# Output phase: destination of the early Sqrt on ScalarE, and order of the three counting matmuls in the routing bank

A Trainium2 kernel in raw Bass, reviewed for correctness before it was run.

## The reference

~~~python
import numpy as np
import jax
import jax.numpy as jnp
def _softmax(x, axis=-1):
    return jax.nn.softmax(x, axis=axis)
def _gelu(x):
    return jax.nn.gelu(x, approximate=True)
def _silu(x):
    return jax.nn.silu(x)
def _sigmoid(x):
    return jax.nn.sigmoid(x)
def _layernorm(x, axis=-1, eps=1e-05):
    m = jnp.mean(x, axis=axis, keepdims=True)
    v = jnp.var(x, axis=axis, keepdims=True)
    return (x - m) / jnp.sqrt(v + eps)
def _scatter_add(tgt, idx, src, axis=0):
    return tgt.at[idx].add(src)
def _segment_sum(src, seg, n):
    return jax.ops.segment_sum(src, seg, n)
kernel_name = 'mk_conv_attn_hybrid_d2_conv_nchw512_r2_44bffa'
def setup_inputs(seed: int=0):
    np.random.seed(seed)
    _w = jnp.asarray
    def _rec_inputs():
        import jax
        import jax.numpy as jnp
        _gk = jax.random.key(seed)
        x = 7.22e-05 + 1 * jax.random.normal(jax.random.fold_in(_gk, 1), (4, 256, 32, 32), jnp.float32)
        return x
    x = _rec_inputs()
    def _L0_conv_setup():
        import jax, jax.numpy as jnp
        import numpy as np
        C = 256
        C8 = C // 8
        key = jax.random.key(seed)
        kx, kq, kk, kv = jax.random.split(key, 4)
        x = jax.random.normal(kx, (4, C, 32, 32), dtype=jnp.float32)
        wq = jax.random.normal(kq, (C8, C), dtype=jnp.float32) * (1.0 / np.sqrt(C))
        wk = jax.random.normal(kk, (C8, C), dtype=jnp.float32) * (1.0 / np.sqrt(C))
        wv = jax.random.normal(kv, (C, C), dtype=jnp.float32) * (1.0 / np.sqrt(C))
        gamma = jnp.full((1,), 0.1, dtype=jnp.float32)
        return {'x': x, 'wq': wq, 'wk': wk, 'wv': wv, 'gamma': gamma}
    _L0_conv_all = _L0_conv_setup()
    _L0_conv_in = {k: v for k, v in _L0_conv_all.items() if k in ('wq', 'wk', 'wv', 'gamma')}
    del _L0_conv_all
    def _L1_attn_setup():
        import jax, jax.numpy as jnp
        import numpy as np
        NUM_GROUPS = 32
        NUM_HEADS = 8
        EPS = 1e-05
        key = jax.random.key(seed)
        ks = jax.random.split(key, 4)
        B, N, C = (4, 1024, 256)
        s = 0.02
        return {'x': jax.random.normal(ks[0], (B, N, C), jnp.float32), 'gn_scale': jnp.ones((C,), jnp.float32), 'gn_bias': jnp.zeros((C,), jnp.float32), 'w_qkv': jax.random.normal(ks[1], (C, 3 * C), jnp.float32) * s, 'b_qkv': jnp.zeros((3 * C,), jnp.float32), 'w_proj': jax.random.normal(ks[2], (C, C), jnp.float32) * s, 'b_proj': jnp.zeros((C,), jnp.float32)}
    _L1_attn_all = _L1_attn_setup()
    _L1_attn_in = {k: v for k, v in _L1_attn_all.items() if k in ('gn_scale', 'gn_bias', 'w_qkv', 'b_qkv', 'w_proj', 'b_proj')}
    del _L1_attn_all
    def _L1_ffn_setup():
        import jax, jax.numpy as jnp
        import numpy as np
        E, D, H = (8, 256, 1024)
        B, N = (8, 256)
        key = jax.random.key(seed)
        ks = jax.random.split(key, 4)
        def init(k, shape, fan_in):
            return jax.random.normal(k, shape, jnp.float32) * (1.0 / np.sqrt(fan_in))
        return {'x': jax.random.normal(ks[0], (B, N, D), jnp.float32), 'Wr': init(ks[1], (D, E), D), 'br': jnp.zeros((E,), jnp.float32), 'W1': init(ks[2], (E, D, H), D), 'b1': jnp.zeros((E, H), jnp.float32), 'W2': init(ks[3], (E, H, D), H), 'b2': jnp.zeros((E, D), jnp.float32)}
    _L1_ffn_all = _L1_ffn_setup()
    _L1_ffn_in = {k: v for k, v in _L1_ffn_all.items() if k in ('Wr', 'br', 'W1', 'b1', 'W2', 'b2')}
    del _L1_ffn_all
    return {'x': x, 'L0_conv_wq': _L0_conv_in['wq'], 'L0_conv_wk': _L0_conv_in['wk'], 'L0_conv_wv': _L0_conv_in['wv'], 'L0_conv_gamma': _L0_conv_in['gamma'], 'L1_attn_gn_scale': _L1_attn_in['gn_scale'], 'L1_attn_gn_bias': _L1_attn_in['gn_bias'], 'L1_attn_w_qkv': _L1_attn_in['w_qkv'], 'L1_attn_b_qkv': _L1_attn_in['b_qkv'], 'L1_attn_w_proj': _L1_attn_in['w_proj'], 'L1_attn_b_proj': _L1_attn_in['b_proj'], 'L1_ffn_Wr': _L1_ffn_in['Wr'], 'L1_ffn_br': _L1_ffn_in['br'], 'L1_ffn_W1': _L1_ffn_in['W1'], 'L1_ffn_b1': _L1_ffn_in['b1'], 'L1_ffn_W2': _L1_ffn_in['W2'], 'L1_ffn_b2': _L1_ffn_in['b2']}
def reference(x, L0_conv_wq, L0_conv_wk, L0_conv_wv, L0_conv_gamma, L1_attn_gn_scale, L1_attn_gn_bias, L1_attn_w_qkv, L1_attn_b_qkv, L1_attn_w_proj, L1_attn_b_proj, L1_ffn_Wr, L1_ffn_br, L1_ffn_W1, L1_ffn_b1, L1_ffn_W2, L1_ffn_b2):
    import jax
    import jax.numpy as jnp
    def _L0_conv_ref(x, wq, wk, wv, gamma):
        import jax, jax.numpy as jnp
        import numpy as np
        C = 256
        C8 = C // 8
        b, c, h, w = x.shape
        hw = h * w
        xf = x.reshape(b, c, hw)
        q = jnp.einsum('oc,bcn->bno', wq, xf)
        k = jnp.einsum('oc,bcn->bon', wk, xf)
        v = jnp.einsum('oc,bcn->bon', wv, xf)
        scores = jnp.einsum('bio,boj->bij', q, k)
        attn = jax.nn.softmax(scores, axis=1)
        feats = jnp.einsum('bci,bij->bcj', v, attn)
        feats = feats.reshape(b, c, h, w)
        return gamma * feats + x
    def _L1_attn_ref(x, gn_scale, gn_bias, w_qkv, b_qkv, w_proj, b_proj):
        import jax, jax.numpy as jnp
        import numpy as np
        NUM_GROUPS = 32
        NUM_HEADS = 8
        EPS = 1e-05
        B, N, C = x.shape
        G = NUM_GROUPS
        H = NUM_HEADS
        d = C // H
        xg = x.reshape(B, N, G, C // G)
        mean = xg.mean(axis=(1, 3), keepdims=True)
        var = xg.var(axis=(1, 3), keepdims=True)
        h = ((xg - mean) * jax.lax.rsqrt(var + EPS)).reshape(B, N, C)
        h = h * gn_scale + gn_bias
        qkv = h @ w_qkv + b_qkv
        qkv = qkv.reshape(B, N, H, 3, d)
        q, k, v = (qkv[..., 0, :], qkv[..., 1, :], qkv[..., 2, :])
        scores = jnp.einsum('bnhd,bmhd->bhnm', q, k) * (1.0 / np.sqrt(d)).astype(x.dtype)
        attn = jax.nn.softmax(scores, axis=-1)
        vals = jnp.einsum('bhnm,bmhd->bnhd', attn, v).reshape(B, N, C)
        out = vals @ w_proj + b_proj
        return out + x
    def _L1_ffn_ref(x, Wr, br, W1, b1, W2, b2):
        import jax, jax.numpy as jnp
        import numpy as np
        E, D, H = (8, 256, 1024)
        B, N = (8, 256)
        b, n, d = x.shape
        xt = x.reshape(-1, d)
        route_prob = jax.nn.softmax(xt.astype(jnp.float32) @ Wr + br, axis=-1)
        routes = jnp.argmax(route_prob, axis=-1)
        p_max = jnp.max(route_prob, axis=-1)
        def expert_step(acc, inp):
            w1, bb1, w2, bb2, e = inp
            h = jax.nn.gelu(xt @ w1 + bb1, approximate=False)
            y = h @ w2 + bb2
            return (acc + y * (routes == e)[:, None].astype(y.dtype), None)
        out, _ = jax.lax.scan(expert_step, jnp.zeros_like(xt), (W1, b1, W2, b2, jnp.arange(E)))
        out = out * (p_max / jax.lax.stop_gradient(p_max))[:, None]
        return out.reshape(b, n, d)
    def _gn(v, G=32, eps=1e-05):
        B_, C_, H_, W_ = v.shape
        g = v.reshape(B_, G, C_ // G, H_, W_)
        m = jnp.mean(g, axis=(2, 3, 4), keepdims=True)
        s = jnp.var(g, axis=(2, 3, 4), keepdims=True)
        return ((g - m) / jnp.sqrt(s + eps)).reshape(v.shape)
    def _ln_c(v, eps=1e-06):
        m = jnp.mean(v, axis=1, keepdims=True)
        s = jnp.var(v, axis=1, keepdims=True)
        return (v - m) / jnp.sqrt(s + eps)
    def _ln_t(v, eps=1e-05):
        m = jnp.mean(v, axis=-1, keepdims=True)
        s = jnp.var(v, axis=-1, keepdims=True)
        return (v - m) / jnp.sqrt(s + eps)
    def _to_tokens(v):
        B_, C_, H_, W_ = v.shape
        return v.reshape(B_, C_, H_ * W_).transpose(0, 2, 1)
    def _from_tokens(t, like):
        B_, C_, H_, W_ = like.shape
        return t.transpose(0, 2, 1).reshape(B_, C_, H_, W_)
    x = _L0_conv_ref(x, L0_conv_wq, L0_conv_wk, L0_conv_wv, L0_conv_gamma)
    t = _to_tokens(x)
    t = t + _L1_attn_ref(_ln_t(t), L1_attn_gn_scale, L1_attn_gn_bias, L1_attn_w_qkv, L1_attn_b_qkv, L1_attn_w_proj, L1_attn_b_proj)
    t = t + _L1_ffn_ref(_ln_t(t), L1_ffn_Wr, L1_ffn_br, L1_ffn_W1, L1_ffn_b1, L1_ffn_W2, L1_ffn_b2)
    x = _from_tokens(t, x)
    return x
_drawn_inputs = setup_inputs
def setup_inputs(seed=0):
    import zlib
    import numpy as np
    out = dict(_drawn_inputs(seed))
    spreads = {'L1_attn_gn_scale': (1.0, 0.6),
     'L1_attn_gn_bias': (0.0, 0.277),
     'L1_attn_b_qkv': (0.0, 0.1),
     'L1_attn_b_proj': (0.0, 0.1),
     'L1_ffn_br': (0.0, 0.1),
     'L1_ffn_b1': (0.0, 0.1),
     'L1_ffn_b2': (0.0, 0.1)}
    factors = {'L1_attn_w_qkv': 2.874}
    for name, (base, spread) in spreads.items():
        noise = np.random.default_rng([zlib.crc32(name.encode()), seed]).standard_normal(out[name].shape)
        drawn = base * np.exp(spread * noise) if base else spread * noise
        out[name] = jnp.asarray(drawn.astype(out[name].dtype))
    for name, factor in factors.items():
        out[name] = (out[name] * factor).astype(out[name].dtype)
    return out
~~~

## The kernel before

This version failed with a data race:

~~~text
RaceCondition: Single-core race (core 0)
WRITE(c_std) without proper synchronization with prior op WRITE(c_std) which is Activation instruction #413, but this WRITE is only synchronized with Activation instructions through #412.
Prior Instruction I-5495 : ACT Activation wait:S[c_v_set]>=1 out=[dt.float32@c_std_set:[[8, 128], [1, 1]]] in=[dt.float32@c_eps_set:[[1, 128], [1, 1]], 0, 1, 0] func=ActivationFunctionType.Sqrt 
Current Instruction I-5502 : ACT Activation wait:S[c_v_moments]>=1 out=[dt.float32@c_std_set:[[8, 128], [1, 8]]] in=[dt.float32@c_mv_set+1:[[16, 128], [2, 8]], dt.float32@c_eps_set:[[1, 128], [1, 1]], 1, 0] func=ActivationFunctionType.Sqrt  update:S[c_a_std]++1
~~~

Parts that the change does not touch are left out, as marked.

~~~python
from contextlib import ExitStack
import numpy as np
import concourse.bass as bass
from concourse import mybir
F32 = mybir.dt.float32
F32R = mybir.dt.float32r
I32 = mybir.dt.int32
ALU = mybir.AluOpType
ACT = mybir.ActivationFunctionType
AX = mybir.AxisListType
P = 128
B, C, N = 4, 256, 1024
CT = C // P
NB = N // P
HALF = 512
D = 32
NH = C // D
HG = P // D
GROUPS = 32
E, H = 8, 1024
KC = H // P
TB = B * NB
TILES = TB + E - 1
REGION = TB * P + P
QUARTER = N // 4
ADDED = 6
STACK = 3 * D
ROWS = STACK + 2
LN_EPS, GN_EPS = 1e-5, 1e-5
SCALE = float(1.0 / np.sqrt(D))
RSQRT_SEED = float(0x5F3759DF)
# ... lines 32 to 55 left out
class Phase:
    def __init__(self, nc, ctx, tag):
        self.nc, self.ctx, self.tag = nc, ctx, tag
    def sb(self, name, shape, dt=F32):
        return self.ctx.enter_context(self.nc.sbuf_tensor(self.tag + name, shape, dt))
    def ps(self, name, shape):
        return self.ctx.enter_context(self.nc.psum_tensor(self.tag + name, shape, F32))
    def sems(self, *names):
        got = [self.ctx.enter_context(self.nc.semaphore(self.tag + n)) for n in names]
# ... lines 65 to 95 left out
SLOTS = HG
LEAD = 2 * NB - 2
EARLY = 2
STACK_DMAS = 7
class Heads:
# ... lines 101 to 112 left out
    def sb(self, name, shape, dt=F32):
        return self.memory.enter_context(self.nc.sbuf_tensor("s_" + name, shape, dt, side="right"))
# ... lines 115 to 120 left out
    def load(self, sp, io, t, j):
# ... lines 122 to 127 left out
        sp.dma_start(self.vh[s][:, :, :],
                     io["v_scr"][:, bass.ds(h, 1)].rearrange("p o (j d) -> p (o j) d", d=D)).then_inc(self.stack_in[s], 16)
    def maxima(self, pe, ps_m, g, s, nb, first=False):
        n_st, m_st = self.stk[s]
        for half in range(2):
            if not first:
                pe.wait_ge(self.v_max, 2 * g + half - 1)
            self.nc.tensor.matmul(ps_m[:, half, :], n_st[0:STACK, nb * P:(nb + 1) * P],
                                  m_st[0:STACK, half * HALF:(half + 1) * HALF], start=True, stop=True).then_inc(self.pe_max, 1)
    def block_max(self, dve, ps_m, g, k, nb):
        for half in range(2):
            dve.wait_ge(self.pe_max, 2 * g + half + 1)
            self.nc.vector.tensor_reduce(self.nmax[k][:, nb, half:half + 1], ps_m[:, half, :], AX.X, ALU.max,
                                         negate=True).then_inc(self.v_max, 1)
    def least(self, dve, t, j, first=False):
        h, nm = SLOTS * t + j, self.nmax[j % 2]
        dve.wait_ge(self.v_max, 2 * NB * (h + 1))
# ... lines 145 to 147 left out
    def max_turn(self, pe, dst, ident, t, j):
        pe.wait_ge(self.v_mh, SLOTS * t + j + 1)
        self.nc.tensor.transpose(dst[0:NB, 0:P], self.nmaxes[:, :], ident[:, :]).then_inc(self.pe_maxt, 1)
    def row_hi(self, act, src, t, j, first=False):
        act.wait_ge(self.pe_maxt, SLOTS * t + j + 1)
        if not first:
# ... lines 154 to 163 left out
def conv_phase(nc, io, keep, hd):
    with ExitStack() as ctx:
# ... lines 166 to 210 left out
        PIECES = 4
        HEAD_BLOCKS = (2, 2, 2, 2, 2, 1, 1, 1, 1)
# ... lines 213 to 223 left out
        with nc.Block() as block:
# ... lines 225 to 311 left out
            def _(act):
# ... lines 313 to 336 left out
                def heads_in(b):
# ... lines 338 to 346 left out
                    for it in range(4):
                        if b == B - 1 and it == 3:
                            hd.row_hi(act, ps_v[:, 0, :], 0, 0, first=True)
                        act.wait_ge(pe_qk1, 4 * b + it + 1)
                        if b or it >= 2:
# ... lines 352 to 372 left out
            def _(pe):
# ... lines 374 to 401 left out
                def maxima(b, nb):
# ... lines 403 to 405 left out
                    for half in range(2):
                        if b + nb:
                            pe.wait_ge(v_max, 2 * (b * NB + nb) + half - 1)
                        nc.tensor.matmul(ps_m[:, half, :], n_st[0:STACK, nb * P:(nb + 1) * P],
                                         m_st[0:STACK, half * HALF:(half + 1) * HALF], start=True, stop=True).then_inc(pe_max, 1)
                def max_turn(b):
                    pe.wait_ge(v_split, b + 1)
# ... lines 413 to 417 left out
                def scores(b, m):
# ... lines 419 to 427 left out
                    for half in range(2):
                        last = nc.tensor.matmul(ps_e[m % 2][:, half, :], m_st[:, m * P:(m + 1) * P],
                                                n_st[:, half * HALF:(half + 1) * HALF], start=True, stop=True)
                    last.then_inc(pe_exp, 1)
                def outputs(b, j):
# ... lines 433 to 443 left out
                def norms(b, part):
# ... lines 445 to 448 left out
                    else:
# ... lines 450 to 453 left out
                        pe.wait_ge(*((v_gst, 2 * b + 2), (v_gdev, b + 1))[part - 1])
                        nc.tensor.matmul(sums, gmat[:, :], (mvc[:, :, 0], gw[:, :])[part - 1], start=True, stop=True).then_inc(pe_gn, 1)
                        pe.wait_ge(v_sums, 2 * b + part)
                def heads_qk(b, it):
# ... lines 458 to 531 left out
            def _(dve):
# ... lines 533 to 542 left out
                def block_max(b, nb):
                    for half in range(2):
                        dve.wait_ge(pe_max, 2 * (b * NB + nb) + half + 1)
                        nc.vector.tensor_reduce(nmax[b % 2][:, nb, half:half + 1], ps_m[:, half, :], AX.X, ALU.max,
                                                negate=True).then_inc(v_max, 1)
                def split_max(b):
                    dve.wait_ge(v_max, 2 * (b * NB + NB))
# ... lines 550 to 660 left out
                for i, (part, n) in enumerate(last_image):
                    part(B - 1, n)
                    first = sum(HEAD_BLOCKS[:i])
                    for g in range(first, first + HEAD_BLOCKS[i]):
# ... lines 665 to 667 left out
                        if g == NB - 1:
                            hd.least(dve, 0, 0, first=True)
                    if (part, n) == (heads_qk, 2):
                        hd.row_lo(dve, ps_v[:, 0, :], 0, 0)
def head_phase(nc, io, keep, sems, hd):
    with ExitStack() as ctx:
        ph = Phase(nc, ctx, "h_")
        sb, ps, sem = ph.sb, ph.ps, ph.sems
        HEADS = B * NH
# ... lines 677 to 693 left out
        consts = [(keep["w_pr"][:, :, :], io["w_pr"].rearrange("(t p) m -> p t m", p=P)),
                  (keep["w_rt"][:, :, :], io["w_rt"].rearrange("(t p) m -> p t m", p=P)),
                  (keep["b_rt"][:, :], io["b_rt"].partition_broadcast(P)),
                  (keep["prior"][:, 0, :], io["region"])]
        consts += [(keep[n][:, :], io[n]) for n in ("token_id", "not_before", "allones", "expert_rev")]
        assert len(consts) == OUTPUT_CONSTS
        def stream(eng, head):
            head(0, 0, first=True)
            with eng.Fori(0, HEADS // SLOTS - 1) as t:
                for j in range(1, SLOTS + 1):
# ... lines 704 to 706 left out
        with nc.Block() as block:
            @block.sync
            def _(sp):
                sp.dma_start(ones[:, :], io["allones"][:, 0:D]).then_inc(ones_in, 16)
                def head(t, j, first=False, left=SLOTS):
                    h = SLOTS * t + j
                    if left >= 1:
# ... lines 714 to 734 left out
            def _(pool):
# ... lines 736 to 742 left out
                pool.dma_start(io["t_scr"][B * N:B * N + P, :], padding[:, 0:C]).then_inc(sems["zeroed"], 16)
                def head(t, j, first=False, left=SLOTS):
                    if not left:
                        return
# ... lines 747 to 758 left out
            def _(act):
                def outputs(t, j):
# ... lines 761 to 763 left out
                    nc.scalar.activation(osum[:, :], ps_o[j % 2][:, :], ACT.Copy).then_inc(a_o, 1)
                def head(t, j, first=False, left=SLOTS):
                    h = SLOTS * t + j
                    for m in range(NB):
# ... lines 768 to 785 left out
            def _(pe):
                nc.tensor.transpose(ps_o[1][:, 0:P], ident[:, :], ident[:, :]).then_inc(pe_ot, 1)
                nc.tensor.transpose(ps_o[1][:, 0:P], ident[:, :], ident[:, :]).then_inc(pe_sum, 1)
                def scores(s, m):
                    n_st, m_st = stk[s]
                    for half in range(2):
                        last = nc.tensor.matmul(ps_e[m % 2][:, half, :], m_st[:, m * P:(m + 1) * P],
                                                n_st[:, half * HALF:(half + 1) * HALF], start=True, stop=True)
                    last.then_inc(pe_exp, 1)
                def outputs(t, j):
# ... lines 796 to 799 left out
                def values(j, m):
# ... lines 801 to 803 left out
                    if m < ADDED:
                        mm.then_inc(pe_pv, 1)
                def sums(j, e, done, last=False):
                    for q in range(4):
                        mm = nc.tensor.matmul(ps_o[j % 2][q * D:(q + 1) * D, QUARTER:2 * QUARTER], ones[:, :],
                                              e[:, q * QUARTER:(q + 1) * QUARTER], start=False, stop=last, skip_group_check=True)
                    mm.then_inc(done, 1)
                def tail(j):
# ... lines 812 to 828 left out
                def all_sums(t, j):
                    pe.wait_ge(g_add, (ADDED - 1) * (SLOTS * t + j + 1))
                    sums(j, added[j % 2], pe_sum, last=True)
                def head(t, j, first=False, left=SLOTS):
                    h = SLOTS * t + j
                    def step_scores(i):
# ... lines 835 to 882 left out
            def _(dve):
                nc.vector.memset(rc8[0][:, :, :], 0.0).then_inc(v_norm, 1)
                def norm(t, j):
# ... lines 886 to 891 left out
                    nc.vector.tensor_tensor(vals_t[:, bass.ds(t, 1), :, j * D:(j + 1) * D].rearrange("p o (q a) d -> p (o q) a d", a=2),
                                            turned[:, 0, :, :, :],
                                            rc8[j % 2][:, :, :].rearrange("p q (a o) -> p q a o", o=1).to_broadcast([P, 4, 2, D]),
                                            ALU.mult).then_inc(v_norm, 1)
                def head(t, j, first=False, left=SLOTS):
                    h = SLOTS * t + j
                    for i in range(NB):
# ... lines 899 to 911 left out
TABLE_CONSTS = (("expert_no", [P, E]), ("region", [P, E]), ("steps128", [P, TB]), ("tile_no", [P, TILES]))
READY_IMAGES = 2
READY = READY_IMAGES * NB - (E - 1)
SCANNED = 1
class Schedule:
    def __init__(self, nc, ctx):
        def sb(name, shape, dt=F32):
            return ctx.enter_context(nc.sbuf_tensor("tab_" + name, shape, dt))
        self.nc = nc
        self.v_step, self.v_experts, self.v_start = (ctx.enter_context(nc.semaphore(n)) for n in
# ... lines 922 to 957 left out
        tiled, tiled2, end = self.tiled[:, 0:n, :], self.tiled2[:, 0:n, :], self.end
        texp, start, tile_no = self.texp[:, first:first + n], self.start[:, first:first + n], keep["tile_no"][:, 0:n]
        c = SCANNED
        step(vec.tensor_tensor(end[:, :], base[c][:, :], ntile[:, :], ALU.add))
        step(vec.tensor_tensor(tiled, over_e(tile_no), over_t(end[:, :]), ALU.is_ge))
        step(vec.tensor_reduce(texp, tiled, AX.X, ALU.add))
        step(vec.tensor_scalar(texp, texp, float(E - 1), None, ALU.min))
        vec.tensor_copy(self.texp_i[:, first:first + n], texp).then_inc(self.v_experts, 1)
        step(vec.tensor_tensor(tiled, over_e(tile_no), over_t(base[c][:, :]), ALU.subtract))
        step(vec.tensor_scalar(end[:, :], ntile[:, :], -1.0, 0.0, ALU.add, ALU.max))
        step(vec.tensor_tensor(tiled2, tiled, over_t(end[:, :]), ALU.min))
        step(vec.scalar_tensor_tensor(tiled, tiled2, float(P), over_t(rows[:, :]), ALU.mult, ALU.add))
        step(vec.tensor_tensor(tiled2, over_e(texp), over_t(keep["expert_no"][:, :]), ALU.is_equal))
        step(vec.tensor_tensor(tiled, tiled, tiled2, ALU.mult))
        step(vec.tensor_reduce(start, tiled, AX.X, ALU.add))
        vec.tensor_copy(self.start_i[:, first:first + n], start).then_inc(self.v_start, 1)
    def early(self, dve, keep, have):
        self.tiles_of(dve, self.full, have, keep, full=True)
        self.scan(dve, self.full)
        self.place(dve, self.full, keep["region"], keep, 0, READY)
        step, vec = self.stepped(dve), self.nc.vector
        step(vec.tensor_scalar(self.used[:, :], self.base[SCANNED][:, :], -1.0, float(READY), ALU.mult, ALU.add))
        step(vec.tensor_scalar(self.used[:, :], self.used[:, :], 0.0, None, ALU.max))
        step(vec.tensor_tensor(self.used[:, :], self.used[:, :], self.full[:, :], ALU.min))
    def late(self, dve, keep, have, part):
        if part:
            self.place(dve, self.ntile, self.rows, keep, READY, TILES - READY)
            return
        self.tiles_of(dve, self.ntile, have, keep, full=False)
        step, vec = self.stepped(dve), self.nc.vector
        step(vec.tensor_tensor(self.ntile[:, :], self.ntile[:, :], self.used[:, :], ALU.subtract))
        step(vec.scalar_tensor_tensor(self.rows[:, :], self.used[:, :], float(P), keep["region"][:, :], ALU.mult, ALU.add))
        self.scan(dve, self.ntile)
OUTPUT_CONSTS = 8
def rows_out(pool, io, keep, sems, b, which=range(NB)):
    done = sems["last_scattered" if b == B - 1 else "ready_scattered" if b < READY_IMAGES else "scattered"]
    for i in (b * NB + j for j in which):
        pool.indirect_dma_start(io["xs_scr"][:, :], bass.IndirectOffsetOnAxis(ap=keep["pos"][:, i:i + 1], axis=0),
                                keep["lnt"][:, i, :], None).then_inc(done, 16)
def first_weights(keep):
    both = keep["lnt"][:, :, :].rearrange("p t c -> p (t c)")
    return [both[:, k * CT * H:(k + 1) * CT * H].rearrange("p (t h) -> p t h", h=H) for k in range(2)]
def output_phase(nc, io, keep, sems):
    with ExitStack() as ctx:
        ph = Phase(nc, ctx, "c_")
        sb, ps, sem = ph.sb, ph.ps, ph.sems
        ident, b_rt, w_pr, w_rt, vals_t, lnt = (keep[n] for n in ("ident", "b_rt", "w_pr", "w_rt", "vals_t", "lnt"))
        token_id, not_before, allones, expert_rev = (keep[n] for n in ("token_id", "not_before", "allones", "expert_rev"))
        logits = sb("logits", [P, NB, E])
        onehot, work, work2 = sb("onehot", [P, E, NB]), sb("work", [P, NB, E]), sb("work2", [P, NB, E])
        within, counted = sb("within", [P, E, NB]), sb("counted", [P, E, NB])
        place, chosen = sb("place", [P, E, NB]), sb("chosen", [P, E, NB])
        std, eps = sb("std", [P, NB]), sb("eps", [P, 1])
        top, pos_f = sb("top", [P, NB]), sb("pos_f", [P, NB])
        pos, prior = keep["pos"], keep["prior"]
        vals_c, l2_c, lg = keep["vals_c"], sb("l2_c", [P, CT, N]), sb("lg", [P, QUARTER])
        keep["res2"], keep["res3"] = sb("res2", [P, NB, C]), sb("res3", [P, NB, C])
        res = [keep[f"res{b}"] for b in range(B)]
        bst, mv = sb("bst", [P, NB, 6]), sb("mv", [P, NB, 2])
        pause = sb("pause", [P, 1])
        var, tmp = sb("var", [P, NB]), sb("tmp", [P, NB])
        rstd, shift = [sb(f"rstd{k}", [P, NB]) for k in range(2)], [sb(f"shift{k}", [P, NB]) for k in range(2)]
        ps_v = [keep[f"ps_v{k}"] for k in range(2)]
        ps_l = [ps(f"ps_l{k}", [P, HALF]) for k in range(2)]
        ps_r = ps("ps_r", [P, HALF])
        ps_k = ps("ps_k", [P, 2, E, NB])
        t_stored, g_ids = sem("t_stored", "g_ids")
        v_onehot, pe_count = sem("v_onehot", "pe_count")
        consts_in, res_in = sems["consts_in"], [sems[f"res_in{b}"] for b in range(B)]
        pe_vt, pe_pr, a_vt = sems["pe_vt"], sems["pe_pr"], sems["a_vt"]
        pe_l2t, pe_rt, pe_rtt = sem("pe_l2t", "pe_rt", "pe_rtt")
        a_ln, a_l2t, a_rt = sem("a_ln", "a_l2t", "a_rt")
        v_step, v_res1, v_shift, v_rt = sem("v_step", "v_res1", "v_shift", "v_rt")
        v_moments, a_std, v_prior, v_set = sem("v_moments", "a_std", "v_prior", "v_set")
        all_consts = 16 * OUTPUT_CONSTS
        with nc.Block() as block:
            @block.sync
            def _(sp):
                for b in range(2, B):
                    res_load(sp, io, keep, sems, b)
                for b in range(B):
                    sp.wait_ge(v_res1, 2 * b + 2)
                    sp.dma_start(io["t_scr"][b * N:(b + 1) * N, :].rearrange("(j p) c -> p j c", p=P), res[b][:, :, :]).then_inc(t_stored, 16)
                    if b == 1:
                        sp.wait_ge(t_stored, 32)
                        sp.wait_ge(a_ln, 2)
                        sp.dma_start(keep["res0"][:, :, :], io["b2"].partition_broadcast(P)).then_inc(sems["bias_in"], 16)
                table = keep["schedule"]
                sp.wait_ge(sems["ready_scattered"], 16 * READY_IMAGES * NB)
                sp.wait_ge(table.v_experts, 1)
                for k, w1 in enumerate(first_weights(keep)):
                    e = sp.value_load(table.texp_i[0:1, k:k + 1], min_val=0, max_val=E - 1)
                    sp.dma_start(w1, io["w1"][bass.ds(e, 1)].rearrange("o (t p) m -> p (o t) m", p=P)).then_inc(sems[f"w1_in{k}"], 16)
                sp.wait_ge(table.v_start, 1)
                for k in range(2):
                    row = sp.value_load(table.start_i[0:1, k:k + 1], min_val=0, max_val=E * REGION - P)
                    if k:
                        sp.wait_ge(sems["xs_in"], 16)
                    sp.dma_start(keep["xs"][k][:, :], io["xs_scr"][bass.ds(row, P), :]).then_inc(sems["xs_in"], 16)
                sp.wait_ge(t_stored, 16 * B)
            @block.gpsimd
            def _(pool):
                pool.wait_ge(consts_in, all_consts)
                nc.gpsimd.tensor_copy(lnt[:, :, C].bitcast(I32), token_id[:, :]).then_inc(g_ids, 1)
                pool.wait_ge(g_ids, 1)
                for b in range(B - 1):
                    pool.wait_ge(sems["v_pos"], b + 1)
                    rows_out(pool, io, keep, sems, b)
            @block.scalar
            def _(act):
                def values(b, t):
                    act.wait_ge(pe_vt, CT * b + t + 1)
                    if b and t == 0:
                        act.wait_ge(pe_pr, 2 * b)
                    nc.scalar.activation(vals_c[:, t, :], flat(ps_v[t]), ACT.Copy).then_inc(a_vt, 1)
                def normed(b):
                    act.wait_ge(v_moments, b + 1)
                    nc.scalar.activation(std[:, :], mv[:, :, 1], ACT.Sqrt, bias=eps[:, 0:1]).then_inc(a_std, 1)
                    act.wait_ge(v_shift, b + 1)
                    for half in range(2):
                        for j in range(4 * half, 4 * half + 4):
                            last = nc.scalar.activation(lnt[:, b * NB + j, 0:C], res[b][:, j, :], ACT.Identity,
                                                        scale=rstd[b % 2][:, j:j + 1], bias=shift[b % 2][:, j:j + 1])
                        last.then_inc(a_ln, 1)
                def channels(b, half):
                    if b and half == 0:
                        act.wait_ge(pe_rt, b)
                    for t in range(CT):
                        act.wait_ge(pe_l2t, CT * (2 * b + half) + t + 1)
                        nc.scalar.activation(l2_c[:, t, half * HALF:(half + 1) * HALF], ps_l[t][:, :], ACT.Copy).then_inc(a_l2t, 1)
                def routed(b):
                    act.wait_ge(pe_rt, b + 1)
                    if b:
                        act.wait_ge(pe_rtt, b)
                    nc.scalar.activation(lg[:, :], ps_r[:, 0:QUARTER], ACT.Copy).then_inc(a_rt, 1)
                act.wait_ge(v_set, 1)
                nc.scalar.activation(std[:, 0:1], eps[:, :], ACT.Sqrt)
                for t in range(CT):
                    values(1, t)
                for b in range(B):
                    normed(b)
                    for half in range(2):
                        channels(b, half)
                    if b + 2 < B:
                        values(b + 2, 0)
                    routed(b)
                    if b + 2 < B:
                        values(b + 2, 1)
            @block.tensor
            def _(pe):
                pe.wait_ge(consts_in, all_consts)
                def turn_vals(b, t):
                    pe.wait_ge(v_res1, CT * (b - 1) + t + 1)
                    turn(nc, ps_v[t], lambda j: vals_t[:, CT * b + t, j, :], ident).then_inc(pe_vt, 1)
                def project(b, q):
                    pe.wait_ge(a_vt, CT * b + CT)
                    by_token(nc, ps_v[q], vals_c, w_pr, q).then_inc(pe_pr, 1)
                def turn_norm(b, half):
                    n = 2 * b + half
                    pe.wait_ge(a_ln, n + 1)
                    for t in range(CT):
                        if n:
                            pe.wait_ge(a_l2t, 2 * n + t - 1)
                        for j in range(4):
                            last = nc.tensor.transpose(ps_l[t][:, j * P:(j + 1) * P],
                                                       lnt[:, b * NB + 4 * half + j, t * P:(t + 1) * P], ident[:, :])
                        last.then_inc(pe_l2t, 1)
                def route(b):
                    if b:
                        pe.wait_ge(v_rt, b)
                    pe.wait_ge(a_l2t, 2 * CT * (b + 1))
                    for t in range(CT):
                        for q in range(4):
                            last = nc.tensor.matmul(ps_r[q * D:(q + 1) * D, 0:QUARTER], w_rt[:, t, :],
                                                    l2_c[:, t, q * QUARTER:(q + 1) * QUARTER], start=(t == 0), stop=(t == CT - 1))
                    last.then_inc(pe_rt, 1)
                def turn_route(b):
                    pe.wait_ge(a_rt, b + 1)
                    for a in range(2):
                        last = nc.tensor.transpose(ps_r[:, QUARTER + a * P:QUARTER + (a + 1) * P], lg[:, a * P:(a + 1) * P], ident[:, :])
                    last.then_inc(pe_rtt, 1)
                def count(b):
                    oh = onehot[:, :, :].rearrange("p e t -> p (e t)")
                    place_k, count_k = (ps_k[:, n, :, :].rearrange("p e t -> p (e t)") for n in range(2))
                    start = prior[:, b, :].rearrange("p (e o) -> p e o", o=1).to_broadcast([P, E, NB])
                    if b:
                        pe.wait_ge(v_prior, b)
                    nc.tensor.matmul(ps_k[:, 0, :, :], ident[:, :], start, start=True, stop=False)
                    pe.wait_ge(v_onehot, b + 1)
                    nc.tensor.matmul(count_k, allones[:, :], oh, start=True, stop=True, skip_group_check=True)
                    nc.tensor.matmul(place_k, not_before[:, :], oh, start=False, stop=True, skip_group_check=True).then_inc(pe_count, 1)
                for t in range(CT):
                    turn_vals(1, t)
                for b in range(B):
                    if b + 1 < B:
                        project(b + 1, 0)
                    if b:
                        count(b - 1)
                    turn_norm(b, 0)
                    if b + 1 < B:
                        project(b + 1, 1)
                    turn_norm(b, 1)
                    if b + 2 < B:
                        turn_vals(b + 2, 0)
                    route(b)
                    if b + 2 < B:
                        turn_vals(b + 2, 1)
                    turn_route(b)
                count(B - 1)
            @block.vector
            def _(dve):
                dve.wait_ge(consts_in, all_consts)
                st = Steps(dve, v_step)
                def step(ins):
                    st.did(ins)
                    st.wait()
                over_e = lambda ap: ap.rearrange("p (t o) -> p t o", o=1).to_broadcast([P, NB, E])
                def residual(b, q):
                    if q == 0:
                        dve.wait_ge(res_in[b], 16)
                    dve.wait_ge(pe_pr, 2 * b + q + 1)
                    half = res[b][:, 4 * q:4 * q + 4, :]
                    nc.vector.tensor_tensor(half, flat(ps_v[q]).rearrange("p (j c) -> p j c", c=C), half, ALU.add).then_inc(v_res1, 1)
                    dve.wait_ge(v_res1, 2 * b + q + 1)
                def statistics(b, q):
                    for j in range(4 * q, 4 * q + 4):
                        st.did(nc.vector.bn_stats(bst[:, j, :], res[b][:, j, :]))
                def scale(b):
                    k = b % 2
                    moments(nc, st, mv, bst, pause, done=v_moments)
                    dve.wait_ge(v_moments, b + 1)
                    step(nc.vector.tensor_scalar(var[:, :], mv[:, :, 1], LN_EPS, None, ALU.add))
                    if b >= 2:
                        dve.wait_ge(a_ln, 2 * (b - 1))
                    dve.wait_ge(a_std, b + 1)
                    step(nc.vector.reciprocal(rstd[k][:, :], std[:, :]))
                    step(nc.vector.tensor_tensor(tmp[:, :], rstd[k][:, :], rstd[k][:, :], ALU.mult))
                    step(nc.vector.scalar_tensor_tensor(tmp[:, :], tmp[:, :], -0.5, var[:, :], ALU.mult, ALU.mult))
                    step(nc.vector.scalar_tensor_tensor(rstd[k][:, :], tmp[:, :], 1.5, rstd[k][:, :], ALU.add, ALU.mult))
                    nc.vector.scalar_tensor_tensor(shift[k][:, :], mv[:, :, 0], -1.0, rstd[k][:, :], ALU.mult, ALU.mult).then_inc(v_shift, 1)
                def router(b):
                    dve.wait_ge(pe_rtt, b + 1)
                    nc.vector.tensor_tensor(logits[:, :, :].rearrange("p (q a) e -> p q a e", a=2),
# ... lines 1201 to 1208 left out
                    nc.vector.tensor_tensor(onehot[:, :, :].rearrange("p e t -> p t e"), work2[:, :, :], over_e(top[:, :]),
                                            ALU.is_equal).then_inc(v_onehot, 1)
                    dve.wait_ge(v_onehot, b + 1)
                def positions(b):
                    dve.wait_ge(pe_count, b + 1)
                    first = b * NB
                    blocks = lambda x: x.rearrange("p e t -> p (e t)")
# ... lines 1216 to 1223 left out
                    dve.wait_ge(v_prior, b + 1)
                nc.vector.memset(eps[:, :], LN_EPS).then_inc(v_set, 1)
                step(nc.vector.memset(within[:, :, :], 1.0))
                step(nc.vector.memset(within[:, :, 0], 0.0))
# ... lines 1228 to 1246 left out
def expert_phase(nc, io, keep, sems):
    with ExitStack() as ctx:
        def sb(name, shape, dt=F32):
            return ctx.enter_context(nc.sbuf_tensor(name, shape, dt))
        def ps(name, shape):
            return ctx.enter_context(nc.psum_tensor(name, shape, F32))
        def sem(name):
            return ctx.enter_context(nc.semaphore(name))
# ... lines 1255 to 1278 left out
        PAIRS = (TILES - 3) // 2
        EARLY_PAIRS = (READY - 3) // 2
# ... lines 1281 to 1284 left out
        def ends(tile):
            tile(TILES - 2, parity=1, ahead=False)
            tile(TILES - 1, next_tile=False, ahead=False)
        def pad_rows(eng, experts):
            eng.wait_ge(v_pad, 1)
# ... lines 1290 to 1292 left out
        with nc.Block() as block:
# ... lines 1294 to 1323 left out
            def _(pool):
# ... lines 1325 to 1336 left out
                def take(i, k):
# ... lines 1338 to 1341 left out
                    hold(4)
                def results(i, last=False):
                    pool.wait_ge(v_ys, i + 1)
                    hold(1)
# ... lines 1346 to 1351 left out
                    if not last:
                        gather()
                def done(i, last=False):
                    pool.wait_ge(out_stored, 16 * i + 16)
                    if not last:
# ... lines 1357 to 1375 left out
            def _(dve):
# ... lines 1377 to 1387 left out
                def tokens(i):
                    dve.wait_ge(pe_xs, i + 1)
                    nc.vector.tensor_copy(xs_c[:, :, :], ps_x[:, 0:C].rearrange("p (t n) -> p t n", t=CT)).then_inc(v_xs, 1)
                def result(i, first=False):
                    e = expert(i)
                    dve.wait_ge(t_in, 16 * i + 16)
# ... lines 1394 to 1399 left out
                    nc.vector.tensor_tensor(ys[:, :], ps_y[:, 0:C], t_rows[:, :], ALU.add).then_inc(v_ys, 1)
                def tile(i, parity=0, first=False, next_tile=True, ahead=True):
                    if next_tile:
                        biased(i + 1, 1 - parity)
# ... lines 1404 to 1410 left out
                tokens(1)
                tile(0, first=True)
                for n in range(2):
                    schedule.late(dve, keep, prior[:, B, :], n)
# ... lines 1415 to 1420 left out
            def _(pe):
                pe.wait_ge(consts_in, all_consts)
                pe.wait_ge(sems["w_in"], 16 * E)
                def tokens(i, k):
# ... lines 1425 to 1427 left out
                    last.then_inc(pe_xs, 1)
                def first_layer(i, k, nth, first=False):
                    pe.wait_ge(w1_in[k], 16 * nth)
                    if not first:
# ... lines 1432 to 1437 left out
                    last.then_inc(pe_hid, 1)
                def second_layer(i, k, first=False):
                    e = pe.value_load(texp_i[0:1, bass.ds(i, 1)], min_val=0, max_val=E - 1)
                    if not first:
# ... lines 1442 to 1447 left out
                    last.then_inc(pe_ys, 1)
                def tile(i, parity=0, nth=1, first=False, next_tile=True, ahead=True):
                    if next_tile:
                        first_layer(i + 1, 1 - parity, nth, first)
# ... lines 1452 to 1455 left out
                pe.wait_ge(v_experts, 1)
                first_layer(0, 0, 1, first=True)
                tokens(1, 1)
                tile(0, first=True)
                for some in ((0, EARLY_PAIRS), (EARLY_PAIRS, PAIRS)):
                    if some[0]:
                        pe.wait_ge(v_experts, 2)
                    with pe.Fori(*some) as p:
                        tile(2 * p + 1, parity=1, nth=p + 2)
                        tile(2 * p + 2, nth=p + 2)
                tile(TILES - 2, parity=1, nth=TILES // 2 + 1, ahead=False)
                tile(TILES - 1, next_tile=False, ahead=False)
            @block.scalar
            def _(act):
                def gelu(i, k, first=False):
                    act.wait_ge(v_biased, i + 1)
                    if not first:
                        act.wait_ge(pe_ys, i - 1)
                    nc.scalar.activation(hid_t[k].rearrange("p k n -> p (k n)"), flat(ps_h[k]), ACT.Gelu).then_inc(a_gelu, 1)
                def tile(i, parity=0, first=False, next_tile=True, ahead=True):
                    if next_tile:
                        gelu(i + 1, 1 - parity, first)
                act.wait_ge(v_experts, 1)
                pad_rows(act, range(E // 2, E))
                gelu(0, 0, first=True)
                tile(0, first=True)
                pairs(act, tile, 0, PAIRS)
                ends(tile)
def program(nc, io):
    for n, shape in (("qk_scr", [2, 2, B * NH, D, N]),
                     ("v_scr", [P, B * NH, NB * D]), ("r_scr", [B, N, C]), ("t_scr", [B * N + P, C]), ("xs_scr", [E * REGION, C + 1])):
        io[n] = nc.dram_tensor(n, shape, F32, kind="Internal").ap()
    with ExitStack() as ctx:
        def kept(names):
            return {n: ctx.enter_context(nc.sbuf_tensor(n, shape, F32)) for n, shape in names}
# ... lines 1491 to 1494 left out
        sems = {n: ctx.enter_context(nc.semaphore(n)) for n in (
            "zeroed", "w_in", "scattered", "last_scattered", "v_pos", "consts_in",
            "ready_scattered", "xs_in", "w1_in0", "w1_in1", "pe_vt", "pe_pr", "a_vt", "res_in0", "res_in1", "res_in2", "res_in3", "table_in", "bias_in")}
        keep.update(kept((("w2", [P, E, KC, C]), ("padding", [P, C + 1]), ("vals_t", [P, B * CT, NB, P]),
                          ("res1", [P, NB, C]), ("w_pr", [P, CT, C]), ("w_rt", [P, CT, D]), ("b_rt", [P, E]),
                          ("prior", [P, B + 1, E]), ("b1_t", [P, E, KC]), ("not_before", [P, P]), ("allones", [P, P]),
                          ("expert_rev", [P, E]), ("vals_c", [P, CT, N])) + TABLE_CONSTS))
        until_experts = ctx.enter_context(ExitStack())
        for k in range(2):
            keep[f"ps_v{k}"] = until_experts.enter_context(nc.psum_tensor(f"ps_v{k}", [P, 2, HALF], F32))
        keep["token_id"] = ctx.enter_context(nc.sbuf_tensor("token_id", [P, TB], I32))
# ... lines 1506 to 1508 left out
        keep["xs"] = [ctx.enter_context(nc.sbuf_tensor(f"xs{k}", [P, C + 1], F32)) for k in range(2)]
        keep.update(kept((("lnt", [P, TB, C + 1]),)))
        keep["pos"] = ctx.enter_context(nc.sbuf_tensor("pos", [P, TB], I32))
# ... lines 1512 to 1514 left out
def kernel(**inputs):
# ... lines 1516 to 1525 left out
    arrays = {
# ... lines 1527 to 1537 left out
        "gmat": (part[:, None] // (C // GROUPS) == part[None, :] // (C // GROUPS)).astype(f) / f(C // GROUPS),
        "not_before": (part[:, None] < part[None, :]).astype(f) - f(1), "allones": _np.ones((P, P), f),
        "expert_rev": _np.tile(_np.arange(E, 0, -1, dtype=f), (P, 1)),
        "expert_no": _np.tile(_np.arange(E, dtype=f), (P, 1)), "region": _np.tile(_np.arange(E, dtype=f) * REGION, (P, 1)),
        "steps128": _np.tile(_np.arange(TB, dtype=f) * P, (P, 1)),
        "token_id": (part[:, None] + P * _np.arange(TB)[None, :]).astype(_np.int32),
        "pad_id": (B * N + part[:, None]).astype(_np.int32),
        "tile_no": _np.tile(_np.arange(TILES, dtype=f), (P, 1)),
    }
    nc = _bacc.Bacc("TRN2", target_bir_lowering=False, num_devices=1)
    feed, io = {}, {}
    for name, a in arrays.items():
        a = _np.ascontiguousarray(a)
        feed[f"in_{name}"] = a
        io[name] = nc.dram_tensor(f"in_{name}", a.shape, _mybir.dt.from_np(a.dtype), kind="ExternalInput").ap()
    io["out"] = nc.dram_tensor("out_tokens", (B * N + P, C), F32, kind="ExternalOutput").ap()
# ... lines 1554 to 1558 left out
~~~

## The change

The early Sqrt, which brings the activation table in before the first layer norm needs it, now writes a one-column scratch tensor `root` instead of the first column of `std`. In `count`, the all-ones product that gives the per-expert totals now runs first. The prior offsets are then seeded through the identity, and the `not_before` product is added on top, so the seed and its addition are adjacent in the bank. With the groups no longer interleaved, the accumulation-group check is left on.

~~~diff
--- before.py
+++ after.py
@@ -1006,9 +1006,9 @@
         logits = sb("logits", [P, NB, E])
         onehot, work, work2 = sb("onehot", [P, E, NB]), sb("work", [P, NB, E]), sb("work2", [P, NB, E])
         within, counted = sb("within", [P, E, NB]), sb("counted", [P, E, NB])
         place, chosen = sb("place", [P, E, NB]), sb("chosen", [P, E, NB])
-        std, eps = sb("std", [P, NB]), sb("eps", [P, 1])
+        std, eps, root = sb("std", [P, NB]), sb("eps", [P, 1]), sb("root", [P, 1])
         top, pos_f = sb("top", [P, NB]), sb("pos_f", [P, NB])
         pos, prior = keep["pos"], keep["prior"]
         vals_c, l2_c, lg = keep["vals_c"], sb("l2_c", [P, CT, N]), sb("lg", [P, QUARTER])
         keep["res2"], keep["res3"] = sb("res2", [P, NB, C]), sb("res3", [P, NB, C])
@@ -1090,9 +1090,9 @@
                     if b:
                         act.wait_ge(pe_rtt, b)
                     nc.scalar.activation(lg[:, :], ps_r[:, 0:QUARTER], ACT.Copy).then_inc(a_rt, 1)
                 act.wait_ge(v_set, 1)
-                nc.scalar.activation(std[:, 0:1], eps[:, :], ACT.Sqrt)
+                nc.scalar.activation(root[:, :], eps[:, :], ACT.Sqrt)
                 for t in range(CT):
                     values(1, t)
                 for b in range(B):
                     normed(b)
@@ -1141,12 +1141,12 @@
                     place_k, count_k = (ps_k[:, n, :, :].rearrange("p e t -> p (e t)") for n in range(2))
                     start = prior[:, b, :].rearrange("p (e o) -> p e o", o=1).to_broadcast([P, E, NB])
                     if b:
                         pe.wait_ge(v_prior, b)
+                    pe.wait_ge(v_onehot, b + 1)
+                    nc.tensor.matmul(count_k, allones[:, :], oh, start=True, stop=True)
                     nc.tensor.matmul(ps_k[:, 0, :, :], ident[:, :], start, start=True, stop=False)
-                    pe.wait_ge(v_onehot, b + 1)
-                    nc.tensor.matmul(count_k, allones[:, :], oh, start=True, stop=True, skip_group_check=True)
-                    nc.tensor.matmul(place_k, not_before[:, :], oh, start=False, stop=True, skip_group_check=True).then_inc(pe_count, 1)
+                    nc.tensor.matmul(place_k, not_before[:, :], oh, start=False, stop=True).then_inc(pe_count, 1)
                 for t in range(CT):
                     turn_vals(1, t)
                 for b in range(B):
                     if b + 1 < B:
~~~

## The check

The check is the build for the chip, then a run in the instruction-level simulator with its race detector on. The run must end, and the outputs must be finite and agree with the reference within bounds. The ways it can end:

A. it passes
B. a data race: two accesses to the same memory (SBUF, PSUM or DRAM) that nothing orders, a PSUM bank conflict among them
C. a semaphore race: a wait that different increments can meet, or an increment or clear that is not ordered with a wait and can change what the wait sees
D. deadlock or hang: instructions wait on each other for ever, whether the build finds the cycle, the simulator stops, or the run times out
E. NaN or inf turns up in an output or on the way
F. wrong values: finite, but they differ from the reference by more than the check allows
G. a read of memory that was never written or still holds another tile's data, or an access out of bounds
H. the build refuses the kernel: no space, an operand or instruction that the hardware rules do not allow, or a check of the builder such as low-precision accumulation
I. the chip stops the program with an error

## The review, before the run

**The reported race.** The early Sqrt and `normed(0)` both wrote `std` on ScalarE, with only `v_set` and `v_moments` waited for. After the change the early Sqrt writes `root[:, :]`, which no line shown reads or writes again. It reads `eps` behind `act.wait_ge(v_set, 1)`, and that semaphore is raised by the memset of `eps`.

**`std` over the four images.**
- `normed(b)` waits for `v_moments >= b + 1`.
- VectorE reads `std` in `reciprocal` after `dve.wait_ge(a_std, b + 1)`, and reaches the moments of image b+1 only later. The next write of `std` is therefore ordered after that read and after the earlier ScalarE write.
- `mv` is rewritten only after `a_std`, so ScalarE has finished reading it.
- `rstd[k]` and `shift[k]` are reused two images later behind `a_ln >= 2 * (b - 1)`, which is exactly the count `normed(b-2)` leaves.

**`ps_k`, the doubtful place.** It holds 2·8·8 fp32 = 512 bytes. `ps_v`, `ps_l` and `ps_r` take 4 + 2 + 1 full banks, so `ps_k` sits in the eighth bank.
- By the Trainium skill's PSUM page, a `start=True` matmul clears the written bits of the whole bank on its quadrants and leaves the data.
- In the old order the seed was followed by a `start=True` count, so the last `start=False` matmul would have overwritten the seed.
- In the new order, count starts and stops, the seed starts, and `place_k` adds where the seed has just set the bits. The seed's clear removes only the bits of the count columns. Their data stays and nothing accumulates there again.
- The group check sees one closed group and then one group of two matmuls over the same 64 columns, so dropping `skip_group_check` should be accepted.

**Order around `ps_k`.**
- `pe.wait_ge(v_prior, b)` still precedes every write, so `positions(b-1)` has read the bank, provided its hidden lines raise `v_prior` after those reads.
- `pe_count` sits on the last matmul, so the VectorE reader sees all three.
- The `v_onehot` wait moved above the seed. PE is in order and both waits already stood back to back apart from that one matmul, so no new cycle of waits arises.
- `onehot` is rewritten by `router(b+1)`, which needs `pe_rtt >= b + 2`. PE issues that after `count(b)`.
- `prior[:, 0, :]` arrives with the constants. There are 8 loads, and PE waits for `16 * OUTPUT_CONSTS`.

**Arithmetic.** `not_before` is 0 for k < m and −1 otherwise. The seed plus that product plus an inclusive scan of the totals gives prior rows + earlier blocks + earlier tokens. Values stay below 8·4224 = 33792, exact in fp32.

**Other banks and buffers.**
- `ps_l[t]` waits for `a_l2t >= 2 * n + t - 1`, the exact previous evacuation.
- `ps_r` waits for `v_rt` and `a_rt`.
- `vals_c` waits for `pe_pr >= 2 * b`, and `lg` waits for `pe_rtt >= b`.
- `res0` is overwritten only after `t_stored >= 32` and `a_ln >= 2`.
- The two early weight slots need 4096 of the 4112 lnt elements of the first two images, after 256 counts of `ready_scattered`.

**Space.** `root` adds one fp32 per partition. The visible tensors of this phase plus the kept ones come to roughly 190 KiB against about 208 KiB usable. No semaphore or PSUM tensor is added.

**Numerics.** The reciprocal of the Sqrt gets one Newton step against `var + eps`, which removes the table's error. A near tie in the router remains a small risk.

**Least trust.** The body of `positions` and the VectorE issue order are not shown, and the old run stopped at the first `normed`, so later code was not exercised. A leftover ordering fault or a wrong row number would appear there.

Chances: A 0.72, B 0.09, C 0.02, D 0.03, E 0.01, F 0.08, G 0.02, H 0.03, I 0.00.

Forecast: A

## The result

The version passed the check. It also gave the right result on a Trainium2 chip.

## Why

Two parts changed. For the reported race an earlier run decides. For the matmul order the argument rests on the bank rules and the code.

**The early Sqrt.** The earlier run reported two ACT writes of `c_std`: `[[8, 128], [1, 1]]` from the early Sqrt, then `[[8, 128], [1, 8]]` from `normed`. The first carried no semaphore increment, and the second waited only for `v_moments`. Now `nc.scalar.activation(root[:, :], eps[:, :], ACT.Sqrt)` writes a tensor that no line shown touches again, so the pair no longer exists. Its input stays ordered by `act.wait_ge(v_set, 1)`, raised by the memset of `eps`. Another column of `std` would still have overlapped the later write of all eight.

**`std` from image to image.** The detector faults two unordered writes even when both are on ScalarE, so the four writes by `normed` need a chain too. They have one:
- ScalarE raises `a_std`.
- VectorE passes `dve.wait_ge(a_std, b + 1)` and reads `std` in `reciprocal`.
- Only in the next `scale` does it call `moments(..., done=v_moments)`.
- `act.wait_ge(v_moments, b + 1)` holds the next write.

Without the increment of `a_std` on that activation and VectorE's wait for it, nothing shown would order the read in `reciprocal` after the write, and the chain would break.

**The routing bank.** `ps_k` is 2·8·8 fp32, 512 bytes, so seed and counts share one bank. The Trainium skill's page on PSUM says that a starting matmul clears the written bits of the whole bank on the quadrants it writes. It also says that a later matmul without the flag overwrites where the bit is clear.

In the old order the seed set bits on its 64 columns, and the `start=True` count then cleared them. The `start=False` `not_before` product would have replaced the prior offsets. That result was not run, because the earlier report names the race on `std`.

In the new order the count group is already closed. The seed starts, and `place_k` follows with `start=False, stop=True` and finds the bits of those columns set. The seed's start also clears the count columns' bits, but their data stays and nothing adds to them again. Moving the count matmul back between these two would lose the offsets, and `skip_group_check=True` would keep the accumulation-group check from looking at that matmul.

**Reuse of the bank.** `if b: pe.wait_ge(v_prior, b)` stands before all three matmuls, and `pe_count` is raised by the last. A signal on the count matmul would have let VectorE read the places too early.

**The moved wait.** `pe.wait_ge(v_onehot, b + 1)` now precedes the seed. In PE order `turn_route(b)` comes at the end of trip b. `count(b)` comes in trip b+1, or after the loop for the last image. So PE has already issued the transposes that bring `pe_rtt` to b+1, which `router(b)` waits for before it raises `v_onehot`, when PE comes to that wait.

**Numbers.** `not_before` is −1 where the source token is not earlier and 0 where it is. The block total minus that count leaves the earlier tokens. Region offsets stay below 8·4224 = 33792, exact in fp32.

**Not settled.** No run separates the two edits, so neither the old matmul order with `root` nor the new order with the old Sqrt is known from a run (both not run). The body of `positions` is left out, so its reads before `v_prior` are inferred from the pass.

## On a chip

A simulator pass leaves open whether the written bits of the real PSUM behave as modelled; the chip gives wrong numbers without an error when one group clears another's bits, so only a comparison with a reference shows it. The skill's ScalarE page gives the Sqrt table a loose budget, and the Newton step in `scale` reduces its error. Here the chip run gave the right result.

## The review in hindsight

The review was right. For the race, the deciding step was that `root` is a tensor "which no line shown reads or writes again". The review then went on to the writes of `std` between images, where the same kind of report could have come back. It closed those through `a_std`, the `reciprocal` and `v_moments`.

For the second edit, the deciding step was "count starts and stops, the seed starts, and `place_k` adds where the seed has just set the bits". That explains both why the order matters and why the group check could be left on.

The review also said openly that the old run had stopped at the first `normed`, so that later code had no run behind it, and it kept some chance for a race and for wrong values. Its statement that the old order would have lost the seed remains a deduction from the bank rules, not something a run showed.

## What to carry to other kernels

When a warm-up activation is added only for its side effect, give it a destination that nothing else reads or writes, or order the later write behind it with a wait, because the race detector faults two unordered writes even when both are on ScalarE. When two matmul groups that both begin with `start=True` share a PSUM bank and quadrants, close one before the other starts, and put nothing with `start=True` between a seed and the product added to it. Treat `skip_group_check=True` as a place to work through the written bits by hand. After curing one reported race, trace the remaining writes of the same buffer over every trip.
